# Hand-over from attention to the first expert phase: longer-lived softmax-sum staging buffer, reordered sync-queue and Pool work, later join points

A Trainium2 kernel in raw Bass, reviewed for correctness before it was run.

## The reference

~~~python
import numpy as np
import jax
import jax.numpy as jnp
def _softmax(x, axis=-1):
    return jax.nn.softmax(x, axis=axis)
def _gelu(x):
    return jax.nn.gelu(x, approximate=True)
def _silu(x):
    return jax.nn.silu(x)
def _sigmoid(x):
    return jax.nn.sigmoid(x)
def _layernorm(x, axis=-1, eps=1e-05):
    m = jnp.mean(x, axis=axis, keepdims=True)
    v = jnp.var(x, axis=axis, keepdims=True)
    return (x - m) / jnp.sqrt(v + eps)
def _scatter_add(tgt, idx, src, axis=0):
    return tgt.at[idx].add(src)
def _segment_sum(src, seg, n):
    return jax.ops.segment_sum(src, seg, n)
kernel_name = 'mk_early_fusion_d2_tok_img256_r4_f450c7'
def setup_inputs(seed: int=0):
    np.random.seed(seed)
    _w = jnp.asarray
    def _rec_inputs():
        import jax
        import jax.numpy as jnp
        _rk = jax.random.key(seed)
        x = -7.10856e-05 + 0.999911 * jax.random.normal(jax.random.fold_in(_rk, 1), (8, 64, 128, 64), jnp.float32)
        txt = -0.000161634 + 0.479995 * jax.random.normal(jax.random.fold_in(_rk, 2), (8, 32, 64), jnp.float32)
        return (x, txt)
    x, txt = _rec_inputs()
    def _L0_tok_setup():
        import jax, jax.numpy as jnp
        import numpy as np
        PATCH_LEN = 16
        STRIDE = 8
        PAD = 8
        key = jax.random.key(seed)
        k1, k2 = jax.random.split(key)
        x = jax.random.normal(k1, (32, 64, 128, 64), dtype=jnp.float32)
        in_feat = 64 * (PATCH_LEN // 2 + 1) * 2
        W = jax.random.normal(k2, (64, in_feat), dtype=jnp.float32) * 0.02
        return {'x': x, 'W': W}
    _L0_tok_all = _L0_tok_setup()
    _L0_tok_in = {k: v for k, v in _L0_tok_all.items() if k in ('W',)}
    del _L0_tok_all
    def _L0_attn_setup():
        import jax, jax.numpy as jnp
        import numpy as np
        HEADS = 8
        key = jax.random.key(seed)
        k1, k2, k3 = jax.random.split(key, 3)
        b, n, d = (4, 512, 64)
        x = jax.random.normal(k1, (b, n, d), dtype=jnp.float32)
        w_qkv = jax.random.normal(k2, (d, 3 * d), dtype=jnp.float32) * d ** (-0.5)
        b_qkv = jnp.zeros((3 * d,), dtype=jnp.float32)
        w_out = jax.random.normal(k3, (d, d), dtype=jnp.float32) * d ** (-0.5)
        b_out = jnp.zeros((d,), dtype=jnp.float32)
        return {'x': x, 'w_qkv': w_qkv, 'b_qkv': b_qkv, 'w_out': w_out, 'b_out': b_out}
    _L0_attn_all = _L0_attn_setup()
    _L0_attn_in = {k: v for k, v in _L0_attn_all.items() if k in ('w_qkv', 'b_qkv', 'w_out', 'b_out')}
    del _L0_attn_all
    def _L0_ffn_setup():
        import jax, jax.numpy as jnp
        import numpy as np
        B, S, H, F, E, K = (8, 1024, 64, 128, 16, 2)
        EPS = 1e-05
        key = jax.random.key(seed)
        ks = jax.random.split(key, 9)
        sc = 0.02
        return {'x': jax.random.normal(ks[0], (B, S, H), dtype=jnp.float32), 'gate_w': jax.random.normal(ks[1], (H, E), dtype=jnp.float32) * sc, 'gate_b': jnp.zeros((E,), dtype=jnp.float32), 'w1': jax.random.normal(ks[2], (E, H, F), dtype=jnp.float32) * sc, 'b1': jnp.zeros((E, F), dtype=jnp.float32), 'w2': jax.random.normal(ks[3], (E, F, H), dtype=jnp.float32) * sc, 'b2': jnp.zeros((E, H), dtype=jnp.float32), 'gamma': jnp.ones((H,), dtype=jnp.float32), 'beta': jnp.zeros((H,), dtype=jnp.float32)}
    _L0_ffn_all = _L0_ffn_setup()
    _L0_ffn_in = {k: v for k, v in _L0_ffn_all.items() if k in ('gate_w', 'gate_b', 'w1', 'b1', 'w2', 'b2', 'gamma', 'beta')}
    del _L0_ffn_all
    def _L1_attn_setup():
        import jax, jax.numpy as jnp
        import numpy as np
        U_DECAY = 0.97
        X_DECAY = 0.97
        LN_EPS = 1e-05
        L1_EPS = 1e-12
        def _ln(x):
            m = jnp.mean(x, axis=-1, keepdims=True)
            v = jnp.mean((x - m) ** 2, axis=-1, keepdims=True)
            return (x - m) * jax.lax.rsqrt(v + LN_EPS)
        key = jax.random.key(seed)
        k0, k1, k2, k3 = jax.random.split(key, 4)
        B, T, d, n = (8, 64, 64, 256)
        embeddings = jax.random.normal(k0, (B, T, d), dtype=jnp.float32)
        E = jax.random.normal(k1, (d, n), dtype=jnp.float32) / n ** 0.5
        Dx = jax.random.normal(k2, (n, d), dtype=jnp.float32) / d ** 0.5
        Dy = jax.random.normal(k3, (n, d), dtype=jnp.float32) / d ** 0.5
        return {'embeddings': embeddings, 'E': E, 'Dx': Dx, 'Dy': Dy}
    _L1_attn_all = _L1_attn_setup()
    _L1_attn_in = {k: v for k, v in _L1_attn_all.items() if k in ('E', 'Dx', 'Dy')}
    del _L1_attn_all
    def _L1_ffn_setup():
        import jax, jax.numpy as jnp
        import numpy as np
        B, S, D, H, E, K = (8, 2048, 64, 256, 8, 2)
        key = jax.random.key(seed)
        ks = jax.random.split(key, 7)
        s_in = 1.0 / np.sqrt(D)
        s_hid = 1.0 / np.sqrt(H)
        return {'x': jax.random.normal(ks[0], (B, S, D), dtype=jnp.float32), 'Wg': jax.random.uniform(ks[1], (E, D), jnp.float32, -s_in, s_in), 'bg': jax.random.uniform(ks[2], (E,), jnp.float32, -s_in, s_in), 'W1': jax.random.uniform(ks[3], (E, H, D), jnp.float32, -s_in, s_in), 'b1': jax.random.uniform(ks[4], (E, H), jnp.float32, -s_in, s_in), 'W2': jax.random.uniform(ks[5], (E, D, H), jnp.float32, -s_hid, s_hid), 'b2': jax.random.uniform(ks[6], (E, D), jnp.float32, -s_hid, s_hid)}
    _L1_ffn_all = _L1_ffn_setup()
    _L1_ffn_in = {k: v for k, v in _L1_ffn_all.items() if k in ('Wg', 'bg', 'W1', 'b1', 'W2', 'b2')}
    del _L1_ffn_all
    return {'x': x, 'txt': txt, 'L0_tok_W': _L0_tok_in['W'], 'L0_attn_w_qkv': _L0_attn_in['w_qkv'], 'L0_attn_b_qkv': _L0_attn_in['b_qkv'], 'L0_attn_w_out': _L0_attn_in['w_out'], 'L0_attn_b_out': _L0_attn_in['b_out'], 'L0_ffn_gate_w': _L0_ffn_in['gate_w'], 'L0_ffn_gate_b': _L0_ffn_in['gate_b'], 'L0_ffn_w1': _L0_ffn_in['w1'], 'L0_ffn_b1': _L0_ffn_in['b1'], 'L0_ffn_w2': _L0_ffn_in['w2'], 'L0_ffn_b2': _L0_ffn_in['b2'], 'L0_ffn_gamma': _L0_ffn_in['gamma'], 'L0_ffn_beta': _L0_ffn_in['beta'], 'L1_attn_E': _L1_attn_in['E'], 'L1_attn_Dx': _L1_attn_in['Dx'], 'L1_attn_Dy': _L1_attn_in['Dy'], 'L1_ffn_Wg': _L1_ffn_in['Wg'], 'L1_ffn_bg': _L1_ffn_in['bg'], 'L1_ffn_W1': _L1_ffn_in['W1'], 'L1_ffn_b1': _L1_ffn_in['b1'], 'L1_ffn_W2': _L1_ffn_in['W2'], 'L1_ffn_b2': _L1_ffn_in['b2']}
def reference(x, txt, L0_tok_W, L0_attn_w_qkv, L0_attn_b_qkv, L0_attn_w_out, L0_attn_b_out, L0_ffn_gate_w, L0_ffn_gate_b, L0_ffn_w1, L0_ffn_b1, L0_ffn_w2, L0_ffn_b2, L0_ffn_gamma, L0_ffn_beta, L1_attn_E, L1_attn_Dx, L1_attn_Dy, L1_ffn_Wg, L1_ffn_bg, L1_ffn_W1, L1_ffn_b1, L1_ffn_W2, L1_ffn_b2):
    import jax
    import jax.numpy as jnp
    def _L0_tok_ref(x, W):
        import jax, jax.numpy as jnp
        import numpy as np
        PATCH_LEN = 16
        STRIDE = 8
        PAD = 8
        B, C, T, V = x.shape
        xp = jnp.pad(x, ((0, 0), (0, 0), (0, PAD), (0, 0)), mode='edge')
        Tp = T + PAD
        N = (Tp - PATCH_LEN) // STRIDE + 1
        idx = jnp.arange(N)[:, None] * STRIDE + jnp.arange(PATCH_LEN)[None, :]
        patches = xp[:, :, idx, :]
        patches = jnp.transpose(patches, (0, 4, 2, 3, 1))
        xf = jnp.fft.rfft(patches, axis=-2, norm='ortho')
        F = xf.shape[-2]
        x_real = xf.real.reshape(B, V, N, F * C)
        x_imag = xf.imag.reshape(B, V, N, F * C)
        x_emb = jnp.concatenate([x_real, x_imag], axis=-1)
        x_emb = x_emb @ W.T
        return x_emb.reshape(B, V * N, -1)
    def _L0_attn_ref(x, w_qkv, b_qkv, w_out, b_out):
        import jax, jax.numpy as jnp
        import numpy as np
        HEADS = 8
        b, n, d = x.shape
        h = HEADS
        dh = d // h
        scale = d ** (-0.5)
        qkv = x @ w_qkv + b_qkv
        q, k, v = jnp.split(qkv, 3, axis=-1)
        to_heads = lambda t: t.reshape(b, n, h, dh).transpose(0, 2, 1, 3)
        q, k, v = (to_heads(q), to_heads(k), to_heads(v))
        dots = jnp.einsum('bhid,bhjd->bhij', q, k) * scale
        attn = jax.nn.softmax(dots, axis=-1)
        out = jnp.einsum('bhij,bhjd->bhid', attn, v)
        out = out.transpose(0, 2, 1, 3).reshape(b, n, d)
        return out @ w_out + b_out
    def _L0_ffn_ref(x, gate_w, gate_b, w1, b1, w2, b2, gamma, beta):
        import jax, jax.numpy as jnp
        import numpy as np
        B, S, H, F, E, K = (8, 1024, 64, 128, 16, 2)
        EPS = 1e-05
        gate_logits = x @ gate_w + gate_b
        topk_vals, topk_idx = jax.lax.top_k(gate_logits, K)
        topk_w = jax.nn.softmax(topk_vals, axis=-1)
        h = jax.nn.relu(jnp.einsum('bsh,ehf->bsef', x, w1) + b1)
        expert_out = jnp.einsum('bsef,efh->bseh', h, w2) + b2
        sel = jnp.take_along_axis(expert_out, topk_idx[:, :, :, None], axis=2)
        moe = jnp.sum(topk_w[..., None] * sel, axis=2)
        y = x + moe
        mu = jnp.mean(y, axis=-1, keepdims=True)
        var = jnp.var(y, axis=-1, keepdims=True)
        return (y - mu) / jnp.sqrt(var + EPS) * gamma + beta
    def _L1_attn_ref(embeddings, E, Dx, Dy):
        import jax, jax.numpy as jnp
        import numpy as np
        U_DECAY = 0.97
        X_DECAY = 0.97
        LN_EPS = 1e-05
        L1_EPS = 1e-12
        def _ln(x):
            m = jnp.mean(x, axis=-1, keepdims=True)
            v = jnp.mean((x - m) ** 2, axis=-1, keepdims=True)
            return (x - m) * jax.lax.rsqrt(v + LN_EPS)
        B, T, d = embeddings.shape
        n = E.shape[1]
        def step(carry, v_prev):
            x_state, rho = carry
            x_update = jax.nn.relu(v_prev @ Dx.T)
            x_t = X_DECAY * x_state + x_update
            x_t = x_t / jnp.maximum(jnp.sum(jnp.abs(x_t), axis=-1, keepdims=True), L1_EPS)
            a_star = jnp.einsum('bdn,bn->bd', rho, x_t)
            y_core = _ln(a_star) @ Dy.T
            y_t = jax.nn.relu(y_core) * jax.nn.relu(x_t)
            v_star = _ln(y_t @ E.T)
            rho_t = U_DECAY * rho + _ln(v_prev)[:, :, None] * x_t[:, None, :]
            return ((x_t, rho_t), v_star)
        x0 = jnp.zeros((B, n), dtype=embeddings.dtype)
        rho0 = jnp.zeros((B, d, n), dtype=embeddings.dtype)
        _, vs = jax.lax.scan(step, (x0, rho0), jnp.swapaxes(embeddings, 0, 1))
        return jnp.swapaxes(vs, 0, 1)
    def _L1_ffn_ref(x, Wg, bg, W1, b1, W2, b2):
        import jax, jax.numpy as jnp
        import numpy as np
        B, S, D, H, E, K = (8, 2048, 64, 256, 8, 2)
        gate_scores = jnp.einsum('bsd,ed->bse', x, Wg) + bg
        topk_scores, topk_idx = jax.lax.top_k(gate_scores, K)
        topk_probs = jax.nn.softmax(topk_scores, axis=-1)
        combine = jnp.sum(topk_probs[..., None] * jax.nn.one_hot(topk_idx, E, dtype=x.dtype), axis=-2)
        out = jnp.zeros_like(x)
        for e in range(E):
            h = jax.nn.relu(jnp.einsum('bsd,hd->bsh', x, W1[e]) + b1[e])
            y = jnp.einsum('bsh,dh->bsd', h, W2[e]) + b2[e]
            out = out + combine[..., e:e + 1] * y
        return out
    h = _L0_tok_ref(x, L0_tok_W)
    h = jnp.concatenate([h, txt], axis=1)
    h = h + _L0_attn_ref(_layernorm(h, axis=-1), L0_attn_w_qkv, L0_attn_b_qkv, L0_attn_w_out, L0_attn_b_out)
    h = h + _L0_ffn_ref(_layernorm(h, axis=-1), L0_ffn_gate_w, L0_ffn_gate_b, L0_ffn_w1, L0_ffn_b1, L0_ffn_w2, L0_ffn_b2, L0_ffn_gamma, L0_ffn_beta)
    h = h + _L1_attn_ref(_layernorm(h, axis=-1), L1_attn_E, L1_attn_Dx, L1_attn_Dy)
    h = h + _L1_ffn_ref(_layernorm(h, axis=-1), L1_ffn_Wg, L1_ffn_bg, L1_ffn_W1, L1_ffn_b1, L1_ffn_W2, L1_ffn_b2)
    return h
_drawn_inputs = setup_inputs
def setup_inputs(seed=0):
    import zlib
    import numpy as np
    out = dict(_drawn_inputs(seed))
    spreads = {'L0_attn_b_qkv': (0.0, 0.1),
     'L0_attn_b_out': (0.0, 0.1),
     'L0_ffn_gate_b': (0.0, 0.1),
     'L0_ffn_b1': (0.0, 0.703),
     'L0_ffn_b2': (0.0, 0.1),
     'L0_ffn_gamma': (1.0, 0.2),
     'L0_ffn_beta': (0.0, 0.1)}
    factors = {'L0_ffn_w1': 4.185, 'L0_ffn_w2': 2.896, 'L1_ffn_b1': 4.857, 'L1_ffn_b2': 3.869}
    for name, (base, spread) in spreads.items():
        noise = np.random.default_rng([zlib.crc32(name.encode()), seed]).standard_normal(out[name].shape)
        drawn = base * np.exp(spread * noise) if base else spread * noise
        out[name] = jnp.asarray(drawn.astype(out[name].dtype))
    for name, factor in factors.items():
        out[name] = (out[name] * factor).astype(out[name].dtype)
    return out
~~~

## The kernel before

This version passed the check below.

Parts that the change does not touch are left out, as marked.

~~~python
from contextlib import ExitStack
import numpy as np
import concourse.bass as bass
from concourse import mybir
from concourse.alu_op_type import AluOpType as ALU
F32 = mybir.dt.float32
BF16 = mybir.dt.bfloat16
U32 = mybir.dt.uint32
ACT = mybir.ActivationFunctionType
AX = mybir.AxisListType
P = 128
B, C, T, V, D = 8, 64, 128, 64, 64
STRIDE, PATCH = 8, 16
WIN = T // STRIDE
TXT = 32
TOK = V * WIN
SEQ = TOK + TXT
NT = -(-SEQ // P)
FULL = SEQ // P
CH = SEQ // 3
NC = SEQ // CH
HEADS, DH = 8, 8
QUAD = 4
HG = HEADS // QUAD
PARTS = 3
PAIRS = [(0, 0), (0, 1), (0, 2), (1, 0), (1, 1), (2, 0)]
SHARE = [(0, 3), (3, 2), (5, 1)]
KS = len(PAIRS) * DH
KMAX = KS + PARTS
LN_EPS = 1e-5
DECAY = 0.97
NN = 256
L1_EPS = 1e-12
EINS = 16
# ... lines 35 to 58 left out
class Program:
    def __init__(self, nc, ctx, arg, const, out):
        self.nc, self.ctx, self.arg, self.const, self.out = nc, ctx, arg, const, out
        self.hid = ctx.enter_context(nc.sbuf_tensor("hid", [P, B, NT, D], F32))
        self.eye = ctx.enter_context(nc.sbuf_tensor("eye", [P, P], F32))
        self.eye_bf = ctx.enter_context(nc.sbuf_tensor("eye_bf", [P, P], BF16))
        self.eps = ctx.enter_context(nc.sbuf_tensor("eps", [P, NT], F32))
        self.minus_half = ctx.enter_context(nc.sbuf_tensor("minus_half", [P, NT], F32))
        self.qk_scr = nc.dram_tensor("qk_scr", (B, 2, HEADS, PARTS, DH, SEQ), BF16, kind="Internal").ap()
        self.inv_scr = nc.dram_tensor("inv_scr", (B, HEADS, SEQ), F32, kind="Internal").ap()
        self.sum_scr = nc.dram_tensor("sum_scr", (B, HG, P, SEQ), F32, kind="Internal").ap()
        self.max_scr = nc.dram_tensor("max_scr", (B * HG, PARTS, QUAD * FULL + 1, P), BF16, kind="Internal").ap()
        self.sems, self.sem_ctx = [], ExitStack()
    def sem(self, name):
        self.sems.append(self.sem_ctx.enter_context(self.nc.semaphore(name)))
        return self.sems[-1]
    def software_dma_sem(self, name):
        return self.ctx.enter_context(self.nc.semaphore(name))
# ... lines 77 to 82 left out
def tokens_project_stage(g, v_all):
    nc, arg, hid = g.nc, g.arg, g.hid
    x, W = arg["x"], arg["L0_tok_W"]
    NB = B // 2
    PIECES = 4
    TP = T // PIECES
    NR = 2 * (PATCH // 2 + 1)
    OJ, OI = 4, D // 4
    QH = FULL // 2
# ... lines 92 to 96 left out
    turned, stored, zeroed, eye_ready, set_up = g.sem("turned"), g.sem("stored"), g.sem("zeroed"), g.sem("eye_ready"), g.sem("set_up")
    stats, moments, rstd, centred, normed = (g.sem("a_" + n) for n in ("stats", "moments", "rstd", "centred", "normed"))
    xn_turned, xT_ready, qk_done, v_done, v_kept = (g.sem("a_" + n) for n in ("xn_turned", "xT_ready", "qk_done", "v_done", "v_kept"))
    part, sent = [g.sem(f"a_part{i}") for i in range(PARTS)], [g.sem(f"a_sent{i}") for i in range(PARTS)]
    rest = g.sem("a_rest")
    t_stats, t_moments, t_rstd, t_centred, t_normed = (g.sem("t_" + n) for n in ("stats", "moments", "rstd", "centred", "normed"))
    t_turned, t_xT, t_qk, t_v, t_kept, t_part, t_rest, t_sent = (
        g.sem("t_" + n) for n in ("turned", "xT", "qk", "v", "kept", "part", "rest", "sent"))
    with ExitStack() as c:
        sb = lambda n, s, d=F32: c.enter_context(nc.sbuf_tensor(n, s, d))
        ps = lambda n, s: c.enter_context(nc.psum_tensor(n, s, F32))
# ... lines 108 to 161 left out
        def _(pool):
# ... lines 163 to 175 left out
            def scale(b):
                e = b % 2
                pool.wait_ge(moments, FULL * (b + 1))
                nc.gpsimd.tensor_tensor(rs[:, e, 1, :], mv[:, e, :, 1], g.eps[:, 0:FULL], ALU.add).then_inc(rstd, 1)
                pool.wait_ge(rstd, 2 * b + 1)
                nc.gpsimd.tensor_tensor(rs[:, e, 0, :], rs[:, e, 1, :], g.minus_half[:, 0:FULL], ALU.pow).then_inc(rstd, 1)
            pool.wait_ge(t_moments, B)
            nc.gpsimd.tensor_tensor(trs[:, 1, :], tmv[:, :, 1], g.eps[0:TXT, 0:B], ALU.add).then_inc(t_rstd, 1)
# ... lines 184 to 365 left out
        def _(dve):
# ... lines 367 to 417 left out
            def normalise(b):
                dve.wait_ge(rstd, 2 * b + 2)
                dve.wait_ge(centred, b + 1)
                if b >= 2:
# ... lines 422 to 474 left out
def attend_stage(g, v_all, own, steps, late_ctx):
    nc = g.nc
    NQ = B * HG
    QN = SEQ - TOK
    WIDE = 512
    PR_RING, S_RING = 12, 3
    FULL_ROWS = QUAD * FULL
    ROWS = FULL_ROWS + 1
    UNITS = [(a, jt, q) for a in range(2) for jt in range(NT) for q in range(QUAD if jt < FULL else 1)] + [(2, 0, 0), (2, 4, 0), (2, FULL, 0)]
    US = len(UNITS)
    LAST = [u for u in range(US) if u + 1 == US or UNITS[u + 1][:2] != UNITS[u][:2]]
    SUMS = 3
    END = [max(u for u in range(US) if UNITS[u][0] == a) + 1 for a in range(SUMS)]
    MS = FULL_ROWS + 3
    half_in = [[g.sem(f"b_half_in{s}{q}") for q in range(HG)] for s in range(2)]
    sums_clear = g.sem("b_sums_clear")
    ones_set = [g.sem(f"b_ones_set{s}") for s in range(2)]
    max_sent, max_in = g.sem("b_max_sent"), [g.sem(f"b_max_in{q}") for q in range(HG)]
    rows_full, rows_free, max_step, max_copied = g.sem("b_rows_full"), g.sem("b_rows_free"), g.sem("b_max_step"), g.sem("b_max_copied")
    scored, exp_done, pv_done = g.sem("b_scored"), g.sem("b_exp_done"), g.sem("b_pv_done")
    sum_copied, sum_sent = g.sem("b_sum_copied"), [g.software_dma_sem(f"b_sum_sent{n}") for n in range(2)]
    w_in, biased, den_in, num_in, inverted, inv_sent, inv_in, att_ready, joined = (
        g.sem("c_" + n) for n in ("w_in", "biased", "den_in", "num_in", "inverted", "inv_sent", "inv_in", "att_ready", "joined"))
    SPAN = SEQ // 16
    keep = lambda n, s: late_ctx.enter_context(nc.sbuf_tensor(n, s, F32))
    w_out, den, inv = keep("c_w_out", [P, D]), keep("c_den", [P, SPAN]), keep("c_inv", [P, SPAN])
    num, inv_wide, attT = keep("c_num", [P, SEQ]), keep("c_inv_wide", [P, SEQ]), keep("c_attT", [P, SEQ])
    def load_sums(sp, b):
        e = b % 2
        for k in range(2):
            sp.wait_ge(sum_sent[k], 16 * SUMS * (b + 1))
        rows = g.sum_scr[b, :, :, :].rearrange("p (i r) t -> r (p i) t", r=32)
        sp.dma_start(den[:, :], rows[DH, :, :].rearrange("h (s n) -> h s n", n=SPAN)).then_inc(den_in, 16)
        if b >= 2:
            sp.wait_ge(att_ready, b - 1)
        sp.dma_start(num[e * D:e * D + D, :], rows[0:DH, :, :].rearrange("d h t -> h d t")).then_inc(num_in, 16)
    def spread_inverse(sp, b):
        e = b % 2
        sp.wait_ge(inverted, b + 1)
        sp.dma_start(g.inv_scr[b, :, :].rearrange("h (s n) -> (h s) n", n=SPAN), inv[:, :]).then_inc(inv_sent, 16)
        sp.wait_ge(inv_sent, 16 * (b + 1))
        sp.dma_start(inv_wide[e * D:e * D + D, :], g.inv_scr[b, :, :].unsqueeze(1).to_broadcast([HEADS, DH, SEQ])).then_inc(inv_in, 16)
    def invert(dve, b):
        dve.wait_ge(den_in, 16 * (b + 1))
# ... lines 519 to 532 left out
        pe.wait_ge(att_ready, b + 1)
        for t in range(FULL):
            nc.tensor.matmul(out[:, t * D:t * D + D], attT[r, t * P:t * P + P], w_out[r, :], start=True, stop=True)
        return nc.tensor.matmul(out_text[0:TXT, 0:D], attT[r, TOK:SEQ], w_out[r, :], start=True, stop=True)
    def add_rows(dve, b, out, out_text):
        dve.wait_ge(biased, B + 1)
        nc.vector.tensor_tensor(g.hid[:, b, 0:FULL, :].rearrange("p t d -> p (t d)"), g.hid[:, b, 0:FULL, :].rearrange("p t d -> p (t d)"),
                                out, ALU.add).then_inc(joined, 1)
        nc.vector.tensor_tensor(g.hid[0:TXT, b, FULL, :], g.hid[0:TXT, b, FULL, :], out_text[0:TXT, 0:D], ALU.add).then_inc(joined, 1)
        dve.wait_ge(joined, 2 * b + 2)
    own["late"] = (load_sums, spread_inverse, invert, divide, project, add_rows)
    with ExitStack() as c:
        sb = lambda n, s, d=F32: c.enter_context(nc.sbuf_tensor(n, s, d))
        ps = lambda n, s: c.enter_context(nc.psum_tensor(n, s, F32))
        q_st = [sb(f"b_q{s}", [P, QUAD, SEQ], BF16) for s in range(2)]
        k_st = [sb(f"b_k{s}", [P, QUAD, SEQ], BF16) for s in range(2)]
        prob = sb("b_prob", [P, PR_RING, WIDE])
        sums = sb("b_sums", [P, 2, WIDE])
        m3 = sb("b_m3", [P, ROWS, 2])
        neg_max = sb("b_neg_max", [P, ROWS])
        max_rest = sb("b_max_rest", [P, ROWS])
        max_part = sb("b_max_part", [P, PARTS, ROWS], BF16)
        max_row = sb("b_max_row", [ROWS, PARTS, P], BF16)
        bias = sb("c_bias", [P, D])
        p_m = ps("b_p_m", [P, 2, 2, 512])
        p_s = ps("b_p_s", [P, S_RING, 512])
        p_o = ps("b_p_o", [P, 512])
        own["fold"] = (p_m[:, 0, 0, :], p_m[:, 0, 1, :], p_m[:, 1, 0, :])
        own["p_g"], own["p_l"] = p_m[:, 1, 1, :], p_m[:, 1, 0, :]
        sync_steps, pool_steps, tensor_steps, scalar_steps, vector_steps = steps
        block = c.enter_context(nc.Block())
        TURN, JOIN = MS, MS + 1
        TEXT_KEYS, TEXT_ROWS, TEXT_END = FULL_ROWS, FULL_ROWS + 1, FULL_ROWS + 2
        HEAD = 7
        GROUPS = [u for u in range(US) if UNITS[u][0] < 2 and UNITS[u][1] < FULL and UNITS[u][2] == 0]
        TEXT = [u for u in range(US) if UNITS[u][0] < 2 and UNITS[u][1] == FULL]
        TAIL = [u for u in range(US) if UNITS[u][0] == 2]
        BLOCK_END = [u for u in LAST if u + 1 not in TEXT and u not in TAIL[:-1]]
        SLOTS, alone, paired, turn_sums_at = [], {}, {}, {}
        def slot(j, x):
            if j < NQ:
                SLOTS.append((j, x))
            return j < NQ
        def by_itself_at(U, j, x):
            if slot(j, x):
                alone[U].append((j, x))
        def paired_at(U, j, x):
            if slot(j, x):
                paired[U].append((j, x, 0))
                paired[U + 1].append((j, x, 1))
        alone[-1] = []
        for x in range(FULL_ROWS + 3):
            by_itself_at(-1, 0, x)
        for x in range(HEAD):
            if x == 1:
                by_itself_at(-1, 0, TURN)
            by_itself_at(-1, 1, x)
        for j in range(NQ):
            for u in range(US):
                alone[US * j + u], paired[US * j + u] = [], []
            y = HEAD
            for n, u in enumerate(GROUPS):
                U = US * j + u
                if n == 5 and j % HG == 0 and j:
                    turn_sums_at[len(SLOTS)] = j // HG - 1
                if n == 8:
                    by_itself_at(US * j + TEXT[0], j + 1, TEXT_KEYS)
                for at in range(0, 2 if n in (12, 14) else 4, 2):
                    paired_at(U + at, j + 1 + y // FULL_ROWS, y % FULL_ROWS)
                    y += 1
                if n == 8:
                    by_itself_at(U + 3, j + 1, TEXT_ROWS)
                    by_itself_at(U + 3, j + 1, TEXT_END)
                if n == 10 and j % HG == 0 and j:
                    by_itself_at(U + 3, j // HG - 1, JOIN)
                if n == 13:
                    by_itself_at(U + 3, j + 1, TURN)
            for u in TAIL[:-1]:
                by_itself_at(US * j + u, j + 1 + y // FULL_ROWS, y % FULL_ROWS)
                y += 1
        slot_of = {step: X for X, step in enumerate(SLOTS)}
        pair_of = {slot_of[j, x]: U for U in paired for j, x, k in paired[U] if k == 1}
        by_itself = sorted(set(slot_of.values()) - set(pair_of))
        def load_quad(sp, b, p):
            s = b % 2
            heads = slice(p * QUAD, p * QUAD + QUAD)
            for k, (qa, _) in enumerate(PAIRS):
                r = 64 * p + k * DH
                sp.dma_start(q_st[s][r:r + DH, :, :], g.qk_scr[b, 0, heads, qa, :, :].rearrange("h d t -> d h t")).then_inc(half_in[s][p], 16)
            r = 64 * p
            for lo, n in SHARE:
                sp.dma_start(k_st[s][r + lo * DH:r + (lo + n) * DH, :, :],
                             g.qk_scr[b, 1, heads, 0:n, :, :].rearrange("h a d t -> (a d) h t")).then_inc(half_in[s][p], 16)
        HALF_IN = 16 * (len(PAIRS) + len(SHARE))
        def send_max(sp, j):
            b, p = divmod(j, HG)
            s, r = b % 2, 64 * p + KS
            sp.wait_ge(max_copied, j + 1)
# ... lines 631 to 636 left out
                         g.max_scr[j, :, FULL_ROWS, :].rearrange("a (q i) -> a q i", q=QUAD)).then_inc(max_in[p], 16)
        MAX_IN = 16 * (PARTS + 1)
        @block.sync
        def _(sp):
            for b in range(2):
                sp.wait_ge(ones_set[b], 2)
                for p in range(HG):
                    load_quad(sp, b, p)
            for e in range(2):
                sp.dma_start(w_out[e * D:e * D + D, :], g.arg["L0_attn_w_out"]).then_inc(w_in, 16)
            sp.dma_start(bias[:, :], g.arg["L0_attn_b_out"].rearrange("(a d) -> a d", a=1).to_broadcast([P, D])).then_inc(w_in, 16)
            load_experts, load_biases, spread_out, spread_in, _ = sync_steps(sp)
            send_max(sp, 0)
            for j in range(NQ):
                b, p = divmod(j, HG)
                if j + 1 < NQ:
                    send_max(sp, j + 1)
                if b + 2 < B:
                    sp.wait_ge(pv_done, US * (j + 1))
                    load_quad(sp, b + 2, p)
                if j == NQ - 3:
                    load_experts()
                if j == NQ - 1:
                    load_biases()
                    spread_out(0)
                    spread_in(0, (0,))
                if p == HG - 1 and b + 1 < B:
                    load_sums(sp, b)
                    spread_inverse(sp, b)
        def set_ones(do, engine, s):
            for p in range(HG):
                rows = k_st[s][64 * p + 32:64 * p + 64, :, :].rearrange("p h t -> p (h t)").bitcast(U32)
                do.memset(rows, 0x3F803F80).then_inc(ones_set[s], 1)
        @block.gpsimd
        def _(pool):
            set_ones(nc.gpsimd, pool, 1)
            pool.wait_ge(w_in, 48)
            for b in range(B):
                nc.gpsimd.tensor_tensor(g.hid[:, b, 0:FULL, :], g.hid[:, b, 0:FULL, :], bias[:, :].unsqueeze(1).to_broadcast([P, FULL, D]), ALU.add)\
                    .then_inc(biased, 1)
            nc.gpsimd.tensor_tensor(g.hid[0:TXT, :, FULL, :], g.hid[0:TXT, :, FULL, :], bias[0:TXT, :].unsqueeze(1).to_broadcast([TXT, B, D]), ALU.add)\
                .then_inc(biased, 1)
            clear_biases, set_ones_column, rstd_of, _ = pool_steps(pool)
            clear_biases()
            set_ones_column(pool)
            for n in range(NQ * SUMS):
                j, a = divmod(n, SUMS)
                b, p = divmod(j, HG)
                w = WIDE if a < 2 else QN
                if n == NQ * SUMS - SUMS - 2:
                    rstd_of(0)
                    rstd_of(1)
                pool.wait_ge(sum_copied, n + 1)
                pool.dma_start(g.sum_scr[b, p, :, a * WIDE:a * WIDE + w], sums[:, n % 2, 0:w]).then_inc(sum_sent[n % 2], 16)
                if j % HG == 0 and j and a == 0:
                    divide(pool, b - 1)
            for k in range(2):
                pool.wait_ge(sum_sent[k], 16 * NQ * SUMS // 2)
        @block.scalar
        def _(act):
            def copy_sums(n):
                j, a = divmod(n, SUMS)
                w = WIDE if a < 2 else QN
                act.wait_ge(pv_done, US * j + END[a])
                if n >= 2:
                    act.wait_ge(sum_sent[n % 2], 16 * (n // 2))
                nc.scalar.copy(sums[:, n % 2, 0:w], p_o[:, 0:w]).then_inc(sum_copied, 1)
            _, _, _, soften, _, _ = scalar_steps(act, nc.scalar.copy)
            for j in range(NQ):
                for u, (a, jt, q) in enumerate(UNITS):
                    U = US * j + u
                    w = QN if (a, jt) == (2, FULL) else WIDE
                    act.wait_ge(scored, U + 1)
                    if U >= PR_RING:
                        act.wait_ge(pv_done, U - PR_RING + 1)
                    nc.scalar.activation(prob[:, U % PR_RING, 0:w], p_s[:, U % S_RING, 0:w], ACT.Exp, scale=float(D) ** -0.5).then_inc(exp_done, 1)
                    if u in (0, 4) and j:
                        copy_sums(SUMS * j - (2 if u == 0 else 1))
                    if u == END[0] + 4:
                        copy_sums(SUMS * j)
                    if j == NQ - 1 and u == 26:
                        soften(0)
            copy_sums(SUMS * NQ - 2)
            copy_sums(SUMS * NQ - 1)
        @block.vector
        def _(dve):
# ... lines 723 to 727 left out
            def row_max(j, x):
                X = slot_of[j, x]
# ... lines 730 to 751 left out
            def turned(j):
                X = slot_of[j, TURN]
# ... lines 754 to 762 left out
            def join(b):
                X = slot_of[b, JOIN]
# ... lines 765 to 769 left out
            def gate_first_batch():
# ... lines 771 to 786 left out
                keep_gates(0)
            left = [MS] * NQ
            for X, (j, x) in enumerate(SLOTS):
                if X in turn_sums_at:
# ... lines 791 to 802 left out
        def _(pe):
            def rows_ready(j, x):
                X = slot_of[j, x]
                if x == 0:
                    pe.wait_ge(half_in[j // HG % 2][j % HG], HALF_IN * (j // HG // 2 + 1))
                if x == TURN:
                    pe.wait_ge(max_step, 6 * j + 6)
                if X >= 2:
                    pe.wait_ge(rows_free, X - 1)
            def piece(j, x, k):
                b, p = divmod(j, HG)
                s = b % 2
                r = slice(64 * p, 64 * p + KS)
                out = p_m[:, slot_of[j, x] % 2, :, :]
                i, t = divmod(x, FULL)
                for e in range(0, P, 64):
                    last = nc.tensor.matmul(out[e:e + 64, k, :], q_st[s][r, i, t * P + e:t * P + e + 64], k_st[s][r, i, k * WIDE:k * WIDE + WIDE],
                                            start=True, stop=True)
                return last
            def rows(j, x):
                b, p = divmod(j, HG)
                s = b % 2
                r = slice(64 * p, 64 * p + KS)
# ... lines 826 to 838 left out
                elif x < TURN:
                    for bank, lo, w in [(0, 0, WIDE), (1, WIDE, WIDE)] if x == TEXT_ROWS else [(0, TOK, QN)]:
                        for i in range(QUAD):
                            last = nc.tensor.matmul(out[32 * i:32 * i + 32, bank, 0:w], q_st[s][r, i, TOK:SEQ], k_st[s][r, i, lo:lo + w],
# ... lines 843 to 850 left out
            def score(j, u):
                b, p = divmod(j, HG)
                s = b % 2
                r = slice(64 * p, 64 * p + KMAX)
                a, jt, q = UNITS[u]
                U = US * j + u
                out = p_s[:, U % S_RING, :]
                if a < 2 and jt < FULL:
                    for e in range(0, P, 64):
                        last = nc.tensor.matmul(out[e:e + 64, :], k_st[s][r, q, jt * P + e:jt * P + e + 64], q_st[s][r, q, a * WIDE:a * WIDE + WIDE],
                                                start=True, stop=True)
                elif a < 2:
                    for i in range(QUAD):
                        last = nc.tensor.matmul(out[32 * i:32 * i + 32, :], k_st[s][r, i, TOK:SEQ], q_st[s][r, i, a * WIDE:a * WIDE + WIDE],
                                                start=True, stop=True)
                elif jt < FULL:
# ... lines 867 to 874 left out
            def weigh(j, lo, hi):
                b, p = divmod(j, HG)
                a, jt, _ = UNITS[lo]
                v = v_all[:, b, :, :, :]
                n = SUMS * j + a
                if jt == 0 and n:
                    pe.wait_ge(sum_copied, n)
# ... lines 882 to 900 left out
            for j in range(NQ):
                b, p = divmod(j, HG)
                pe.wait_ge(max_in[p], MAX_IN * (b + 1))
                lo = 0
                for u in range(US):
                    U = US * j + u
# ... lines 907 to 913 left out
                    for step in alone[U]:
                        rows(*step)
                    if j == NQ - 1 and u == 4:
                        pe.wait_ge(rows_free, len(SLOTS))
                        fold_weights()
                    if j == NQ - 1 and u in (8, 11, 14):
                        turn_tokens(0, (u - 8) // 3)
                    if j == NQ - 1 and u == 17:
                        logits(0)
                    if j == NQ - 1 and u == 40:
                        turn_gates(0)
                    if u in LAST:
# ... lines 926 to 933 left out
def moe_phase(g, c, pre, E, H, w1_arg, b1_arg, w2_arg, b2_arg, gate_w, gate_b, keep, acc, send, feed, place):
    nc, hid = g.nc, g.hid
    HALVES = H // P
    PR = E // 2
    UN = PR * HALVES
    UB = NC * UN
    GB = UB // 2
    TG = B * GB
    GATES = NC * PR
    XR, HR = 4, 4
    HPC = GB // NC
    (w_in, set_up, folded, w_copied, b_in, kept, c_sent) = (
        g.sem(pre + n) for n in ("w_in", "set_up", "folded", "w_copied", "b_in", "kept", "c_sent"))
    c_in = [[g.sem(f"{pre}c_in{s}{a}") for a in range(NC)] for s in range(2)]
    bias_added = g.sem(pre + "bias_added")
    stats, moments, rstd, centred, normed, doubled = (
        g.sem(pre + n) for n in ("stats", "moments", "rstd", "centred", "normed", "doubled"))
    best, step, gap_ready, gap_exp = (g.sem(pre + n) for n in ("best", "step", "gap_ready", "gap_exp"))
    misc_full, misc_free, looked = g.sem(pre + "misc_full"), g.sem(pre + "misc_free"), g.sem(pre + "looked")
    half_added, both_added = g.sem(pre + "half_added"), g.sem(pre + "both_added")
    gated, hidden_done, relu_done, summed, sum_copied, sent = (
        g.sem(pre + n) for n in ("gated", "hidden", "relu", "summed", "sum_copied", "sent"))
    c_scr = nc.dram_tensor(pre + "c_scr", (B, E, SEQ), F32, kind="Internal").ap()
    FIRST_GROUP = [0] + [max(0, (b - 1) * GB - 4) for b in range(1, B)]
    BIAS_GROUP = [5] + [first + 10 for first in FIRST_GROUP[1:]]
    OUT_GROUP = [(b + 1) * GB + 4 for b in range(B)]
    TURNS, LOGITS, RANK, CHOOSE, KEEP = (0, 1, 2), 3, 4, (5, 6), 7
    INVERT_GROUP, JOIN_GROUP = 2, 7
    order = [(-1, j, "gate", 0, j) for j in (0, 1, 2, 3, 6)]
    for b in range(1, B):
        order += [(FIRST_GROUP[b] + at, 0, "gate", b, j) for j, at in enumerate(TURNS + (LOGITS,))] + [(FIRST_GROUP[b] + KEEP, 0, "gate", b, 6)]
    for b in range(B):
        order += [(OUT_GROUP[b] + r, 1, "out", b, r) for r in range(2)] + [(BIAS_GROUP[b], 3, "bias", b, 0)]
    if feed:
        order.append((JOIN_GROUP, 1, "join", B - 1, 0))
    misc_use = {step[2:]: n for n, step in enumerate(sorted(order))}
    def gate_use(b, j):
        return misc_use["gate", b, j]
    def out_use(b, r):
        return misc_use["out", b, r]
    def join_use():
        return misc_use["join", B - 1, 0]
    def bias_use(b):
        return misc_use["bias", b, 0]
    def biasing(i):
# ... lines 979 to 985 left out
    sb = lambda n, s, d=F32: place[n] if n in place else c.enter_context(nc.sbuf_tensor(pre + n, s, d))
# ... lines 987 to 994 left out
    cen = sb("cen", [P, NT, D])
    flat = sb("flat", [P, NT, D]) if keep is None else None
    xn = sb("xn", [P, NT, 2, D])
    logit = sb("logit", [P, NT, E])
# ... lines 999 to 1007 left out
    LOADS = 4 + 2 + FULL
    def normal(b):
        return keep[:, b, :, :] if keep is not None else flat[:, :, :]
    def sync_steps(sp):
        def load():
# ... lines 1013 to 1030 left out
        def spread_out(b):
# ... lines 1032 to 1034 left out
            sp.wait_ge(c_sent, 32 * (b + 1))
        def spread_in(b, chunks):
            if b >= 2:
                sp.wait_ge(gated, GATES * (b - 1))
                sp.wait_ge(summed, UB * (b - 1))
            for a in chunks:
                cols = slice(a * CH, a * CH + CH)
                for q in range(2):
# ... lines 1043 to 1048 left out
        def main():
            for it in range(B):
                if send and it >= 1:
                    send_out(it - 1)
                if it + 1 < B:
                    spread_out(it + 1)
                    spread_in(it + 1, range(NC))
            if send:
                send_out(B - 1)
                sp.wait_ge(sent, 32 * B)
        return load, load_biases, spread_out, spread_in, main
    def pool_steps(pool):
        def clear_biases():
            nc.gpsimd.memset(b2[:, :, :], 0.0).then_inc(set_up, 1)
        def set_ones(pool):
            pool.wait_ge(set_up, 1)
            nc.gpsimd.memset(xn[:, :, :, D - 1:D], 1.0).then_inc(set_up, 1)
        def rstd_of(b):
            pool.wait_ge(moments, NT * (b + 1))
            nc.gpsimd.tensor_tensor(rs[:, 1, :], mv[:, :, 1], g.eps[:, :], ALU.add).then_inc(rstd, 1)
            pool.wait_ge(rstd, 2 * b + 1)
            nc.gpsimd.tensor_tensor(rs[:, 0, :], rs[:, 1, :], g.minus_half[:, :], ALU.pow).then_inc(rstd, 1)
        def main(stale):
            nc.gpsimd.memset(own["yT"][:, SEQ:NT * P], 0.0).then_inc(set_up, 1)
            if feed:
                divide = own["late"][3]
                divide(pool, B - 1)
            for it in range(B):
                if feed and it == 1:
                    pool.wait_ge(misc_free, join_use() + 1)
                    for sem in stale:
                        pool.sem_clear(sem)
                if feed and it >= 2:
                    feed_drive(g, pool, feed, it - 2)
                if it + 2 < B:
                    rstd_of(it + 2)
                if feed and it >= 1:
                    feed_enter(g, pool, feed, it - 1)
                if feed and it >= 2:
                    feed_recall(g, pool, feed, it - 2)
        return clear_biases, set_ones, rstd_of, main
    def tensor_steps(pe):
        def turn(b, j):
            pe.wait_ge(misc_free, gate_use(b, j))
            if j == 0:
                pe.wait_ge(doubled, b + 1)
            for t in range(4 * j, min(4 * j + 4, NT)):
                last = nc.tensor.transpose(own["p_g"][:, t % 4 * P:t % 4 * P + P], xn[:, t, :, :].rearrange("p q d -> p (q d)"), g.eye[:])
            last.then_inc(misc_full, 1)
        def logits(b):
            pe.wait_ge(misc_free, gate_use(b, 3))
            if b == 0:
# ... lines 1101 to 1156 left out
        def main():
            pe.wait_ge(set_up, 3)
            for it in range(B):
                for gi in range(GB):
# ... lines 1161 to 1168 left out
                    if gi in (4, 5) and it >= 1:
                        turn_out(it - 1, gi - 4)
                    if feed and i == JOIN_GROUP:
                        join_last()
                    for b in biasing(i):
# ... lines 1174 to 1242 left out
    def vector_steps(dve):
# ... lines 1244 to 1247 left out
        def gather(b):
            if b >= 1:
                dve.wait_ge(rstd, 2 * b)
            dve.wait_ge(stats, NT * (b + 1))
            for t in range(NT):
                nc.vector.bn_aggr(mv[:, t, :], st[:, t, :]).then_inc(moments, 1)
        def normalise(b):
            dve.wait_ge(moments, NT * (b + 1))
            nc.vector.tensor_tensor(cen[:, :, :], hid[:, b, :, :], wide(mv[:, :, 0], D), ALU.subtract).then_inc(centred, 1)
            dve.wait_ge(rstd, 2 * b + 2)
            dve.wait_ge(centred, b + 1)
            if keep is None and b >= 1:
                dve.wait_ge(doubled, b)
            nc.vector.tensor_tensor(normal(b), cen[:, :, :], wide(rs[:, 0, :], D), ALU.mult).then_inc(normed, 1)
# ... lines 1262 to 1336 left out
        def main():
            scale(0)
            for it in range(B):
                for gi in range(GB):
# ... lines 1341 to 1346 left out
                    if i + 1 < TG:
                        scale(i + 1)
                    if feed and i == INVERT_GROUP:
                        invert = own["late"][2]
                        invert(dve, B - 1)
                    if feed and i == JOIN_GROUP:
                        join_last()
                    for b in biasing(i):
# ... lines 1355 to 1380 left out
    def main(chunks, stale):
        with ExitStack() as c2:
            sb = lambda n, s: c2.enter_context(nc.sbuf_tensor(pre + n, s, F32))
            ps = lambda n, s: c2.enter_context(nc.psum_tensor(pre + n, s, F32))
            own["xg"], own["hidden"], own["yT"] = sb("xg", [P, XR, CH]), sb("hidden", [P, HR, 2, CH]), sb("yT", [P, NT * P])
            p_z, own["p_y"] = ps("p_z", [P, 2, 2, 512]), ps("p_y", [P, 512])
            own["p_g"], own["p_l"], own["p_z"] = ps("p_g", [P, 512]), ps("p_l", [P, 512]), p_z
            if not place:
                own["c_wide"] = [own["c_wide"][0] + [sb(f"c_wide0{a}", [P, PR, CH]) for a in (1, 2)],
                                 [sb(f"c_wide1{a}", [P, PR, CH]) for a in range(NC)]]
                own["xd"] = own["xd"] + [sb(f"xd{s}", [P, NT * P]) for s in (1, 2)]
            block = c2.enter_context(nc.Block())
            @block.sync
            def _(sp):
                _, _, _, spread_in, run = sync_steps(sp)
                if feed:
                    load_sums, spread_inverse = own["late"][0:2]
                    load_sums(sp, B - 1)
                spread_in(0, chunks)
                if feed:
                    spread_inverse(sp, B - 1)
                run()
            @block.gpsimd
            def _(pool):
                _, _, _, run = pool_steps(pool)
                run(stale)
            @block.tensor
            def _(pe):
                _, _, _, _, run = tensor_steps(pe)
                run()
            @block.scalar
            def _(act):
                _, _, _, _, _, run = scalar_steps(act, nc.scalar.copy)
                run()
            @block.vector
            def _(dve):
                _, _, _, _, _, run = vector_steps(dve)
                run()
    return own, main, (sync_steps, pool_steps, tensor_steps, scalar_steps, vector_steps)
FEED_STEPS = (7, 4, 5)
def feed_buffers(g, c, sums):
    sb = lambda n, s: c.enter_context(g.nc.sbuf_tensor("f_" + n, s, F32))
    return {"sums": sums, "st": sb("st", [P, 3, NT, 6]), "mv": sb("mv", [P, 3, NT, 4]),
            "gamma": sb("gamma", [P, D]), "beta": sb("beta", [P, D]), "grow": sb("grow", [P, NT]),
            "w_in": g.sem("f_w_in"), "step": [g.sem(f"f_step{k}") for k in range(3)],
# ... lines 1426 to 1430 left out
def feed_measure(g, dve, feed, k, b):
    nc, rows = g.nc, g.hid if k == 1 else feed["sums"]
    if k:
        dve.wait_ge(feed["step"][k - 1], FEED_STEPS[k - 1] * (b + 1))
# ... lines 1435 to 1457 left out
def feed_enter(g, pool, feed, b):
    nc, step, n, x = g.nc, feed["step"][0], FEED_STEPS[0] * b, feed["sums"][:, b, :, :]
    wide = lambda v: v[:, :].unsqueeze(1).to_broadcast([P, NT, D])
    feed_rstd(g, pool, feed, 0, b, n)
# ... lines 1462 to 1469 left out
def feed_drive(g, pool, feed, b):
    n = FEED_STEPS[1] * b
    pool.wait_ge(feed["step"][0], FEED_STEPS[0] * (b + 1))
    feed_rstd(g, pool, feed, 1, b, n)
    feed_normalise(g, pool, feed, 1, n + 2, feed["sums"][:, b, :, :], g.hid[:, b, :, :])
def feed_recall(g, pool, feed, b):
    nc, step, n, mv = g.nc, feed["step"][2], FEED_STEPS[2] * b, feed["mv"][:, 2, :, :]
# ... lines 1477 to 1480 left out
    nc.gpsimd.tensor_tensor(mv[:, :, 2], mv[:, :, 2], feed["grow"][:, :], ALU.mult).then_inc(step, 1)
    feed_normalise(g, pool, feed, 2, n + 3, feed["vn"][:, b, :, :], feed["sums"][:, b, :, :])
def drive_block(g, u_all, feed, rate_scr):
    nc, arg, v = g.nc, g.arg, feed["sums"]
    G = DECAY / L1_EPS
    w_in, w_turned, w_ready = g.sem("h_w_in"), g.sem("h_w_turned"), g.sem("h_w_ready")
# ... lines 1487 to 1489 left out
    with ExitStack() as c:
        sb = lambda n, s, d=F32: c.enter_context(nc.sbuf_tensor("h_" + n, s, d))
        ps = lambda n, s: c.enter_context(nc.psum_tensor("h_" + n, s, F32))
# ... lines 1493 to 1501 left out
        PIECES = [(0, 4), (4, 8), (8, 9)]
# ... lines 1503 to 1570 left out
        def _(dve):
            def keep(b, k):
                lo, hi = PIECES[k]
                dve.wait_ge(turned, 3 * b + k + 1)
# ... lines 1575 to 1604 left out
            for k in range(3):
                keep(0, k)
            feed_measure(g, dve, feed, 1, B - 2)
            feed_gather(g, dve, feed, 1, B - 2)
            feed_measure(g, dve, feed, 0, B - 1)
            feed_gather(g, dve, feed, 0, B - 1)
            for b in range(B):
                if b + 1 < B:
                    for k in range(3):
                        keep(b + 1, k)
                if b == 1:
                    feed_measure(g, dve, feed, 2, B - 2)
# ... lines 1617 to 1624 left out
def recall_answer_block(g, x_all, vn_all, rate_scr, own, steps):
    nc, hid, arg = g.nc, g.hid, g.arg
    KW = 2 * NC
    RATES = 3
# ... lines 1629 to 1636 left out
    with ExitStack() as c:
        sb = lambda n, s, d=F32: c.enter_context(nc.sbuf_tensor("k_" + n, s, d))
        ps = lambda n, s: c.enter_context(nc.psum_tensor("k_" + n, s, F32))
# ... lines 1640 to 1653 left out
        AFTER = NT * B
# ... lines 1655 to 1659 left out
        def _(sp):
# ... lines 1661 to 1669 left out
            sp.dma_start(e_raw[:], arg["L1_attn_E"]).then_inc(w_in, 16)
            load_experts, load_biases, spread_out, spread_in, _ = sync_steps(sp)
            load_experts()
            load_biases()
# ... lines 1674 to 1677 left out
            spread_out(0)
            spread_in(0, range(NC))
        @block.gpsimd
        def _(pool):
# ... lines 1682 to 1690 left out
            def v_add(b):
# ... lines 1692 to 1701 left out
                nc.gpsimd.tensor_tensor(hid[:, b, :, :], hid[:, b, :, :], v, ALU.add).then_inc(v_step, 1)
            clear_biases, set_ones, rstd_of, _ = pool_steps(pool)
            clear_biases()
            for b in range(B + 3):
                if 1 <= b <= B:
                    a_scale(b - 1)
                if b == B - 1:
# ... lines 1709 to 1711 left out
                    set_ones(pool)
                    rstd_of(0)
                if b == B:
                    rstd_of(1)
                if b >= 3:
                    v_add(b - 3)
# ... lines 1718 to 1992 left out
def all_stages(g):
    nc, arg = g.nc, g.arg
    with ExitStack() as c:
        sb = lambda n, s: c.enter_context(nc.sbuf_tensor(n, s, F32))
        rate_scr = nc.dram_tensor("rate_scr", (B, SEQ), F32, kind="Internal").ap()
# ... lines 1998 to 2033 left out
STAGES = [all_stages]
_INS = ["x", "txt", "L0_tok_W", "L0_attn_w_qkv", "L0_attn_b_qkv", "L0_attn_w_out", "L0_attn_b_out",
# ... lines 2036 to 2038 left out
_TURNED = ("L1_ffn_W1", "L1_ffn_W2", "L1_ffn_Wg")
def kernel(**inputs):
# ... lines 2041 to 2044 left out
    for name in _INS:
# ... lines 2046 to 2048 left out
        arg[name] = nc.dram_tensor(f"in_{name}", a.shape, mybir.dt.from_np(a.dtype), kind="ExternalInput").ap()
    for name, a in shape_constants().items():
        arrays[f"const_{name}"] = a
        const[name] = nc.dram_tensor(f"const_{name}", a.shape, mybir.dt.from_np(a.dtype), kind="ExternalInput").ap()
    out = nc.dram_tensor("out", (B, SEQ, D), F32, kind="ExternalOutput").ap()
# ... lines 2054 to 2057 left out
~~~

## The change

The change removes stalls around the hand-over of attention sums. The `sums` staging buffer moves into the late context, Pool's explicit wait for its last stores at the end of the attention block is dropped, and the sync engine alone checks `sum_sent` before it reads them. Loads of finished sums are issued ahead of the next quad load. The invert and join steps run a few groups later, so their DMA round trips are hidden. In the expert phase `rstd_of(2)` runs before the last division, and the remaining coefficient chunks are loaded on either side of `spread_inverse`.

~~~diff
--- before.py
+++ after.py
@@ -497,8 +497,9 @@
         g.sem("c_" + n) for n in ("w_in", "biased", "den_in", "num_in", "inverted", "inv_sent", "inv_in", "att_ready", "joined"))
     SPAN = SEQ // 16
     keep = lambda n, s: late_ctx.enter_context(nc.sbuf_tensor(n, s, F32))
     w_out, den, inv = keep("c_w_out", [P, D]), keep("c_den", [P, SPAN]), keep("c_inv", [P, SPAN])
+    sums = keep("b_sums", [P, 2, WIDE])
     num, inv_wide, attT = keep("c_num", [P, SEQ]), keep("c_inv_wide", [P, SEQ]), keep("c_attT", [P, SEQ])
     def load_sums(sp, b):
         e = b % 2
         for k in range(2):
@@ -546,9 +547,8 @@
         ps = lambda n, s: c.enter_context(nc.psum_tensor(n, s, F32))
         q_st = [sb(f"b_q{s}", [P, QUAD, SEQ], BF16) for s in range(2)]
         k_st = [sb(f"b_k{s}", [P, QUAD, SEQ], BF16) for s in range(2)]
         prob = sb("b_prob", [P, PR_RING, WIDE])
-        sums = sb("b_sums", [P, 2, WIDE])
         m3 = sb("b_m3", [P, ROWS, 2])
         neg_max = sb("b_neg_max", [P, ROWS])
         max_rest = sb("b_max_rest", [P, ROWS])
         max_part = sb("b_max_part", [P, PARTS, ROWS], BF16)
@@ -592,9 +592,9 @@
                 alone[US * j + u], paired[US * j + u] = [], []
             y = HEAD
             for n, u in enumerate(GROUPS):
                 U = US * j + u
-                if n == 5 and j % HG == 0 and j:
+                if n == 7 and j % HG == 0 and j:
                     turn_sums_at[len(SLOTS)] = j // HG - 1
                 if n == 8:
                     by_itself_at(US * j + TEXT[0], j + 1, TEXT_KEYS)
                 for at in range(0, 2 if n in (12, 14) else 4, 2):
@@ -602,9 +602,9 @@
                     y += 1
                 if n == 8:
                     by_itself_at(U + 3, j + 1, TEXT_ROWS)
                     by_itself_at(U + 3, j + 1, TEXT_END)
-                if n == 10 and j % HG == 0 and j:
+                if n == 12 and j % HG == 0 and j:
                     by_itself_at(U + 3, j // HG - 1, JOIN)
                 if n == 13:
                     by_itself_at(U + 3, j + 1, TURN)
             for u in TAIL[:-1]:
@@ -650,20 +650,22 @@
             for j in range(NQ):
                 b, p = divmod(j, HG)
                 if j + 1 < NQ:
                     send_max(sp, j + 1)
+                joins = p == HG - 1 and b + 1 < B
+                if joins:
+                    load_sums(sp, b)
                 if b + 2 < B:
                     sp.wait_ge(pv_done, US * (j + 1))
                     load_quad(sp, b + 2, p)
+                if joins:
+                    spread_inverse(sp, b)
                 if j == NQ - 3:
                     load_experts()
                 if j == NQ - 1:
                     load_biases()
                     spread_out(0)
                     spread_in(0, (0,))
-                if p == HG - 1 and b + 1 < B:
-                    load_sums(sp, b)
-                    spread_inverse(sp, b)
         def set_ones(do, engine, s):
             for p in range(HG):
                 rows = k_st[s][64 * p + 32:64 * p + 64, :, :].rearrange("p h t -> p (h t)").bitcast(U32)
                 do.memset(rows, 0x3F803F80).then_inc(ones_set[s], 1)
@@ -689,10 +691,8 @@
                 pool.wait_ge(sum_copied, n + 1)
                 pool.dma_start(g.sum_scr[b, p, :, a * WIDE:a * WIDE + w], sums[:, n % 2, 0:w]).then_inc(sum_sent[n % 2], 16)
                 if j % HG == 0 and j and a == 0:
                     divide(pool, b - 1)
-            for k in range(2):
-                pool.wait_ge(sum_sent[k], 16 * NQ * SUMS // 2)
         @block.scalar
         def _(act):
             def copy_sums(n):
                 j, a = divmod(n, SUMS)
@@ -957,9 +957,9 @@
     FIRST_GROUP = [0] + [max(0, (b - 1) * GB - 4) for b in range(1, B)]
     BIAS_GROUP = [5] + [first + 10 for first in FIRST_GROUP[1:]]
     OUT_GROUP = [(b + 1) * GB + 4 for b in range(B)]
     TURNS, LOGITS, RANK, CHOOSE, KEEP = (0, 1, 2), 3, 4, (5, 6), 7
-    INVERT_GROUP, JOIN_GROUP = 2, 7
+    INVERT_GROUP, JOIN_GROUP = 2, 9
     order = [(-1, j, "gate", 0, j) for j in (0, 1, 2, 3, 6)]
     for b in range(1, B):
         order += [(FIRST_GROUP[b] + at, 0, "gate", b, j) for j, at in enumerate(TURNS + (LOGITS,))] + [(FIRST_GROUP[b] + KEEP, 0, "gate", b, 6)]
     for b in range(B):
@@ -1069,8 +1069,10 @@
             pool.wait_ge(rstd, 2 * b + 1)
             nc.gpsimd.tensor_tensor(rs[:, 0, :], rs[:, 1, :], g.minus_half[:, :], ALU.pow).then_inc(rstd, 1)
         def main(stale):
             nc.gpsimd.memset(own["yT"][:, SEQ:NT * P], 0.0).then_inc(set_up, 1)
+            rstd_of(2)
+            pool.wait_ge(rstd, 6)
             if feed:
                 divide = own["late"][3]
                 divide(pool, B - 1)
             for it in range(B):
@@ -1079,9 +1081,9 @@
                     for sem in stale:
                         pool.sem_clear(sem)
                 if feed and it >= 2:
                     feed_drive(g, pool, feed, it - 2)
-                if it + 2 < B:
+                if 1 <= it and it + 2 < B:
                     rstd_of(it + 2)
                 if feed and it >= 1:
                     feed_enter(g, pool, feed, it - 1)
                 if feed and it >= 2:
@@ -1395,11 +1397,12 @@
                 _, _, _, spread_in, run = sync_steps(sp)
                 if feed:
                     load_sums, spread_inverse = own["late"][0:2]
                     load_sums(sp, B - 1)
-                spread_in(0, chunks)
+                spread_in(0, chunks[0:1])
                 if feed:
                     spread_inverse(sp, B - 1)
+                spread_in(0, chunks[1:])
                 run()
             @block.gpsimd
             def _(pool):
                 _, _, _, run = pool_steps(pool)
~~~

## The check

The check is the build for the chip, then a run in the instruction-level simulator with its race detector on. The run must end, and the outputs must be finite and agree with the reference within bounds. The ways it can end:

A. it passes
B. a data race: two accesses to the same memory (SBUF, PSUM or DRAM) that nothing orders, a PSUM bank conflict among them
C. a semaphore race: a wait that different increments can meet, or an increment or clear that is not ordered with a wait and can change what the wait sees
D. deadlock or hang: instructions wait on each other for ever, whether the build finds the cycle, the simulator stops, or the run times out
E. NaN or inf turns up in an output or on the way
F. wrong values: finite, but they differ from the reference by more than the check allows
G. a read of memory that was never written or still holds another tile's data, or an access out of bounds
H. the build refuses the kernel: no space, an operand or instruction that the hardware rules do not allow, or a check of the builder such as low-precision accumulation
I. the chip stops the program with an error

## The review, before the run

**Staging buffer and dropped Pool wait.**
- ACT writes `sums[:, n % 2, ...]`, and the Pool DMA reads it.
- ACT reuses a half only after `act.wait_ge(sum_sent[n % 2], 16 * (n // 2))`, so each semaphore has one DMA in flight.
- The last two stores (n = 46, 47) now have no explicit Pool wait in the block. Their source is in `late_ctx`, which the late functions of the expert phase still use, so expert buffers cannot be placed over it.
- The reader of `sum_scr` is `load_sums(sp, B - 1)`, which waits for 16·3·8 = 384 on each semaphore. Each receives 24 stores of 16, also 384, so the removed wait was redundant for that read.
- `sum_sent` comes from `software_dma_sem`, outside `g.sems`, so it should not be among the `stale` semaphores.

**Sync order in attention.**
- `load_sums(b)` at j = 2b+1 needs copies up to n = 6b+5, which ACT makes at unit 4 of j = 2b+2.
- PE and ACT reach that point with data already loaded; `send_max(sp, j + 1)` is issued first.
- That last copy waits for `pv_done` at US·(2b+2), so the following quad wait adds nothing.
- The delayed quad (b+2, 1) is first needed by row 0 of j = 2b+5, during j = 2b+3.
- `den` reuse follows the earlier `inverted` wait on the same queue. `num` and `inv_wide` reuse follows `att_ready`.
- `load_experts` at j = 13 now follows `spread_inverse(6)`. That needs the DVE inversion in j = 14; the weights are first folded at j = 15, unit 4. There is no cycle.

**Slots.**
- US = 69 with 16 groups. Inversion moves to unit 28 and JOIN to unit 52.
- At j = 14, group 7, rows of j = 15 remain (y = 21), so the slot keyed by `turn_sums_at` exists.
- Group 12 issues one pair at units 49 and 50, so JOIN splits no pair and precedes TURN at unit 56.
- Division follows ACT's copy at unit 37. With three score banks, PE at unit 52 is well past that.
- `slot_of` recomputes bank parity, and `rows_free` still guards each bank.

**Expert phase misc bank.**
- GB = 12. The new order is gate(1,6) at 7, gate(2,0) at 8, gate(2,1) at 9, join at (9,1), gate(2,2) at 10, bias(1) at (10,3), logits(2) at 11.
- `misc_use` is regenerated by sorting.
- Join after a turn in one group has the same shape as bias(1) after gate(2,2), which already passed. `join_last` sits directly before the `biasing` loop on both PE and DVE.
- Batch 1's gate work, including KEEP, is over by group 7. `p_l` is not needed by batch 2 until group 11.

**Pool order.**
- `rstd_of(2)` waits for 27 moments, and only then does `divide` run.
- This would deadlock only if DVE's `gather(2)` followed `join_last` at group 9.
- PE turns batch 2 at group 8 after `doubled`, which depends on `normalise(2)`, so the gather should come earlier. The exact line is not shown.
- `rstd` holds 4 from batches 0 and 1, so the added wait for 6 is met. The guard `1 <= it` prevents a second `rstd_of(2)`.
- The second expert phase already ran `rstd_of(2)` with no division ahead of it, so reuse of `rs` was already ordered by `moments`.

**Chunk split.**
- Four groups use each chunk, so chunk 0 covers groups 0 to 3 and DVE reaches the inversion at group 2.
- Chunk 2 is needed at group 8 and is issued after `spread_inverse`. There is no cycle.
- Empty `chunks` slice safely.

**Stale clears.** Pool still waits for `misc_free` at `join_use() + 1`. The join follows inversion, spread, division and addition, so late uses of those semaphores precede the clear.

**Space.** The attention peak is unchanged, while the expert phase grows by 4 KiB per partition. A rough count of the visible buffers, with guesses for hidden ones, gives about 196 KiB. The Trainium skill's SBUF page gives about 208 KiB usable. It probably fits, with limited room.

**Numerics.** No arithmetic, shape or dtype changes.

**Least trust:** `rstd_of(2)` ahead of `divide(pool, B - 1)`, because the position of `gather(2)` is hidden; after it, the 4 KiB.

A 78%, B 5%, C 2%, D 7%, E 1%, F 1%, G 1%, H 5%, I 0%.
Forecast: A.

## The result

The version passed the check. It also gave the right result on a Trainium2 chip.

## An earlier try

An earlier version of this change failed with a data race:

~~~text
RaceCondition: Serialization hazard (Pool instruction with Q7 core 4 reading SBUF partitions 64-79 then Pool instruction with Q7 core 0 reading SBUF partitions 64-79): the earlier instruction is Pool instruction #115 and engine Pool is only synchronized with Pool instructions through #114 when the current instruction issues; two Q7 cores both reading, or both writing, the same 16 SBUF partitions at the same time can corrupt data and hang the Pool engine (seen on trn2 hardware). Make the Pool engine wait for the earlier instruction's completion before it issues the current one.
Earlier instruction:
I-16356 :  PL TensorTensor wait:S[d_rstd]>=5 out=[dt.float32@d_rs_set:[[18, 128], [1, 9]]] in=[dt.float32@d_rs_set+9:[[18, 128], [1, 9]], dt.float32@minus_half_set:[[9, 128], [1, 9]]] op=AluOpType.pow  update:S[d_rstd]++1
Current instruction:
I-16360 :  PL TensorTensor wait:S[c_joined]>=12 out=[dt.float32@c_attT_set+67584:[[1056, 64], [1, 1056]]] in=[dt.float32@c_num_set+67584:[[1056, 64], [1, 1056]], dt.float32@c_inv_wide_set+67584:[[1056, 64], [1, 1056]]] op=AluOpType.mult  update:S[c_att_ready]++1
~~~

From that version to this one:

~~~diff
--- before.py
+++ after.py
@@ -1065,18 +1065,19 @@
             nc.gpsimd.memset(xn[:, :, :, D - 1:D], 1.0).then_inc(set_up, 1)
         def rstd_of(b):
             pool.wait_ge(moments, NT * (b + 1))
             nc.gpsimd.tensor_tensor(rs[:, 1, :], mv[:, :, 1], g.eps[:, :], ALU.add).then_inc(rstd, 1)
             pool.wait_ge(rstd, 2 * b + 1)
             nc.gpsimd.tensor_tensor(rs[:, 0, :], rs[:, 1, :], g.minus_half[:, :], ALU.pow).then_inc(rstd, 1)
         def main(stale):
             nc.gpsimd.memset(own["yT"][:, SEQ:NT * P], 0.0).then_inc(set_up, 1)
             rstd_of(2)
+            pool.wait_ge(rstd, 6)
             if feed:
                 divide = own["late"][3]
                 divide(pool, B - 1)
             for it in range(B):
                 if feed and it == 1:
                     pool.wait_ge(misc_free, join_use() + 1)
                     for sem in stale:
                         pool.sem_clear(sem)
                 if feed and it >= 2:
~~~

## Which parts matter

Each of these was run through the same check:

- the change without its part at lines 501 to 550 (from `num, inv_wide, attT = keep("c_num", [P, SEQ]), keep("c_inv_wide", [P, `) of the kernel before: passed the check
- the change without its part at lines 663 to 694 (from `if p == HG - 1 and b + 1 < B:`) of the kernel before: failed with a data race ("RaceCondition: Single-core race (core 0) / WRITE(inv_scr) without proper synchronization with prior op READ(inv_scr) that updates c_inv_in to 16, but this WRITE only waited on c_inv_in >= 0. Both are SDMA packets (numbered per (queue, engine) ring, over the whole run, in the order their producers registered them): prior is packets on HWDGE queue of SP (qSPDynamicHW) engines 0,1,2,3,4,5,6,7 (#143 on engine 0); current is packets on HWDGE queue of SP (qSPDynamicHW) engines 0,1,2,3,4,5,6,7,8,9,10,11,12,13,14,15 (#146 on engine 0): the two DMAs spray these b")
- the change without its part at lines 961 to 1073 (from `INVERT_GROUP, JOIN_GROUP = 2, 7`) of the kernel before: deadlocked ("DeadlockException: Deadlock detected! / simulate(): machine quiescent with 5 timeline(s) still parked — deadlock: /   core 0 I-16269: parked on SemWait { wait: SyncWait { sync_type: semaphore, id: 165, ant_name: Some("d_kept"), wait_mode: sem_ge_imm, wait_value: Some(4), wait_reg: None }, receive_overhead_ns: 0 }")

## Why

**Pool hand-over from `rstd_of(2)` to the last division.** This is the place that an earlier try decides. `rstd_of(2)` ends with a `pow` over all 128 partitions, and `divide(pool, B - 1)` follows it. Batch 7 is odd, so its operands start at partition 64: 67584 = 64 · 1056 in the message.

The message has core 4 reading partitions 64-79 for the `pow`, and core 0 reading the same partitions for the division. Program order alone does not separate the two cores. The inner `pool.wait_ge(rstd, 2 * b + 1)` is a wait for 5. It covers the `add`, instruction #114, but not the `pow`, #115.

The only change from that try to this version is `pool.wait_ge(rstd, 6)`. Batches 0, 1 and 2 each add 2, so 6 means that the third `pow` is complete. The two instructions share no data. The hazard is two Q7 cores reading the same partitions.

**The guard and the hoisted call.** `if 1 <= it and it + 2 < B:` drops the call at `it` 0, and the hoisted `rstd_of(2)` replaces it. The run without lines 961 to 1073 lost the hoisted call but kept the guard, and it deadlocked.

- Pool: the first rstd call left in `main` is `rstd_of(3)`, and it starts by waiting for 36 moments.
- DVE: `gather(3)`, which supplies the last nine of those, starts with `dve.wait_ge(rstd, 2 * b)`, a wait for 6. `normalise(2)` waits for the same 6 with `dve.wait_ge(rstd, 2 * b + 2)`.
- `rstd` stands at 4, and only `rstd_of(3)` itself could now raise it.

So DVE, at the first of these waits that it reaches, would wait for Pool, and Pool, at its `misc_free` wait ahead of `rstd_of(3)`, for the join, which DVE reaches only after that. The parked wait on `d_kept` fits a machine starved this way, but the lines that link the two are not shown. That run also put the join back at group 7, so it does not test `JOIN_GROUP = 9` alone.

**Sync-queue order.** `load_sums(sp, b)` now precedes the quad load, and `spread_inverse(sp, b)` follows it. The old pair at the loop's end had to go. The run without lines 663 to 694 kept it, and the old Pool wait too, so its code spreads the inverse of each of batches 0 to 6 twice. `spread_inverse` waits for `inverted` at `b + 1`, which the second call finds already met. It then wrote `inv_scr` with nothing ordering that write after the first call's read: the message has `c_inv_in` waited only to 0. That run shows that both copies cannot stand together. It does not judge the new order against the old, nor the dropped Pool wait.

**Removed Pool wait.** There are 48 stores, 24 on each semaphore, so each ends at 384. `load_sums(sp, B - 1)` waits for 16 · 3 · 8 = 384 on both before it reads `sum_scr`. The reader is therefore still ordered after the last stores.

**`sums` in the late context.** This keeps the source of the last stores allocated past the attention block. The version without this part passed, so the check does not need it. Which buffer, if any, then took that space is not shown.

**Not settled.** Slot positions 7 and 12, `JOIN_GROUP = 9` and the chunk split were not run one by one. They pass as part of the whole. The line that places `gather(2)` ahead of the join on DVE is not shown; the passing run shows that no cycle arises.

## On a chip

This version also gave the right result on a Trainium2 chip, but the run shown there does not prove that every timing is safe. The tool message says the Q7 overlap of the earlier try can corrupt data and hang the Pool engine on trn2; whether that try would have failed on a chip was not run.

## The review in hindsight

The forecast was right. The counts that decided it hold: 384 on each `sum_sent` semaphore, `rstd` at 4 before the hoisted call, and the guard preventing a second `rstd_of(2)`.

The review also named the riskiest place, `rstd_of(2)` ahead of `divide(pool, B - 1)`, but for another danger. It weighed a deadlock over `gather(2)`, while the earlier try failed there with a data race.

Its step was "`rstd` holds 4 from batches 0 and 1, so the added wait for 6 is met." It checked that the wait can be met and never asked what the wait is for. `pool.wait_ge(rstd, 6)` waits on Pool for Pool's own increment, and the division uses neither `rs` nor `rstd` in the printed message. Such a wait points to ordering between Q7 cores. The Trainium skill's GPSIMD Engine Reference says that consecutive Pool instructions are not a barrier between the cores. The slice `e * D:e * D + D`, which the sync queue uses for `num` and `inv_wide`, puts odd batches at partition 64.

The check passed without the staging buffer's move.

## What to carry to other kernels

When Pool instructions are reordered, compare the start partition and partition count of each instruction with those of the earlier Pool instructions that Pool has not yet waited for. When a call moves out of a loop or within one, check that the loop's guard and the moved call change together, and that the old call is gone: the runs show a deadlock when the call was missing and a race when calls were doubled.
